# A change to a kernel

A Trainium2 kernel in raw Bass. Each change is traced through the code before it is run; then its result is given, and at the end why.

## The inputs

From the reference program:

~~~python
kernel_name = 'mk_decoder_preln_d1_seqx_r2_e27f69'
~~~

The reference program's inputs, by name, type and shape:

~~~text
x: float32 [2, 2048, 512]
ctx_768: float32 [2, 77, 384]
L0_attn_Wq: float32 [512, 512]
L0_attn_Wk: float32 [512, 512]
L0_attn_Wv: float32 [512, 512]
L0_attn_Wo_w: float32 [512, 512]
L0_attn_Wo_b: float32 [512]
L0_attn_span_w: float32 [512, 16]
L0_attn_span_b: float32 [16]
L0_xattn_Wq: float32 [512, 1024]
L0_xattn_Wk: float32 [384, 1024]
L0_xattn_Wv: float32 [384, 1024]
L0_xattn_Wout: float32 [1024, 512]
L0_xattn_bout: float32 [512]
L0_ffn_slot_query: float32 [1, 16, 512]
L0_ffn_d_Wq: float32 [512, 512]
L0_ffn_d_Wk: float32 [512, 512]
L0_ffn_d_Wv: float32 [512, 512]
L0_ffn_d_Wo: float32 [512, 512]
L0_ffn_d_bq: float32 [512]
L0_ffn_d_bk: float32 [512]
L0_ffn_d_bv: float32 [512]
L0_ffn_d_bo: float32 [512]
L0_ffn_c_Wq: float32 [512, 512]
L0_ffn_c_Wk: float32 [512, 512]
L0_ffn_c_Wv: float32 [512, 512]
L0_ffn_c_Wo: float32 [512, 512]
L0_ffn_c_bq: float32 [512]
L0_ffn_c_bk: float32 [512]
L0_ffn_c_bv: float32 [512]
L0_ffn_c_bo: float32 [512]
L0_ffn_e_ln_g: float32 [16, 512]
L0_ffn_e_ln_b: float32 [16, 512]
L0_ffn_e_W1: float32 [16, 512, 2048]
L0_ffn_e_b1: float32 [16, 2048]
L0_ffn_e_Wg: float32 [16, 512, 2048]
L0_ffn_e_bg: float32 [16, 2048]
L0_ffn_e_W2: float32 [16, 2048, 512]
L0_ffn_e_b2: float32 [16, 512]
~~~

## The kernel

This version passes the check below. Parts that the changes do not touch are left out, as marked.

~~~python
from contextlib import ExitStack
import concourse.bass as bass
from concourse import mybir
F32 = mybir.dt.float32
F32R = mybir.dt.float32r
BF16 = mybir.dt.bfloat16
I32 = mybir.dt.int32
ALU = mybir.AluOpType
ACT = mybir.ActivationFunctionType
AX = mybir.AxisListType
P = 128
B, T, D = 2, 2048, 512
KD = D // P
BLK = 512
NT = BLK // P
NBLK = B * T // BLK
BPB = T // BLK
EPS = 1e-5
HG, HPG, DH = 4, 4, 32
H = HG * HPG
# ... lines 21 to 24 left out
def identity(pool, tile, zeroed, ready):
    pool.memset(tile[:, :], 0.0).then_inc(zeroed, 1)
    pool.wait_ge(zeroed, 1)
    pool.affine_select(out=tile[:, :], in_=tile[:, :], compare_op=ALU.not_equal, fill=1.0,
                       base=0, pattern=[[-1, P]], channel_multiplier=1).then_inc(ready, 1)
# ... lines 30 to 45 left out
assert sum(len(at) for at in UNITS_AFTER.values()) == EARLY
# ... lines 47 to 51 left out
def project_self_attention(nc, sem, x, Wq, Wk, Wv, span_w, span_b, q_hi, q_lo, k_hi, k_lo, v_sc, z_sc,
# ... lines 53 to 56 left out
    with ExitStack() as ctx:
        sb = lambda name, shape, dt: ctx.enter_context(nc.sbuf_tensor(name, shape, dt))
        ps = lambda name, shape, dt: ctx.enter_context(nc.psum_tensor(name, shape, dt))
# ... lines 60 to 83 left out
        zeroed = sem("A_zeroed")
        ident_ready = sem("A_ident_ready")
# ... lines 86 to 109 left out
        made = sem("A_made")
# ... lines 111 to 121 left out
        def _(sp):
# ... lines 123 to 130 left out
            def transfers(i, final):
                for u in range(2):
# ... lines 133 to 149 left out
                    for n, (dst_hi, dst_lo) in enumerate(((q_hi, q_lo), (k_hi, k_lo))):
                        sp.wait_ge(lo_ready, (blk + 1) * LOS + (n + 1) * KD)
                        carry(sp, sp_carried)
                        at = slice(n * KD, (n + 1) * KD)
# ... lines 154 to 393 left out
def self_attention(nc, sem, q_hi, q_lo, k_hi, k_lo, v_sc, z_sc, a_sc, ident, identb, later_k, later_q, kh, qh, mx, mm_early):
    ITS = B * HG
    ROWS = HPG * NT
    with ExitStack() as ctx:
        sb = lambda name, shape, dt: ctx.enter_context(nc.sbuf_tensor(name, shape, dt))
        ps = lambda name, shape, dt: ctx.enter_context(nc.psum_tensor(name, shape, dt))
        ones = sb("B_ones", [P, DH], F32)
# ... lines 401 to 420 left out
        made = sem("B_made")
# ... lines 422 to 441 left out
        mixed = sem("B_mixed")
# ... lines 443 to 558 left out
        def _(dve):
# ... lines 560 to 599 left out
            def invert(it, qb, half):
                dve.wait_ge(den_out, it * BPB + qb + 2)
                at = slice(half * BLK // 2, (half + 1) * BLK // 2)
# ... lines 603 to 701 left out
        def _(pe):
# ... lines 703 to 741 left out
            def mix(it, f):
                w0 = width(f)
                qb, kb = FLAT[f]
                first, final = kb == 0, kb == NT * (qb + 1) - 1
                if kb == NT * qb:
                    pe.wait_ge(v_loaded[qb], 16 * (it + 1))
                if first:
                    pe.wait_ge(den_out, it * BPB + qb + 1)
                pe.wait_ge(exp_ready, it * HPG * STEPS + HPG * (f + 1) + SBANKS)
                for h in range(HPG):
                    cols = slice(h * DH, (h + 1) * DH)
                    nc.tensor.matmul(pD[cols, w0:], tiny[:, :], e[:, f % SLOTS_E, h, w0:],
                                     start=first, stop=False, tile_position=(0, h * DH))
                pe.wait_ge(masked, it * STEPS + f + 1)
                pe.wait_ge(masked_last, it * STEPS + f + 1)
                for h in range(HPG):
                    cols = slice(h * DH, (h + 1) * DH)
                    nc.tensor.matmul(pD[cols, w0:], ones[:, :], em[:, f % SLOTS_EM, h, w0:],
                                     start=False, stop=final, tile_position=(0, h * DH))
                if first:
                    pe.wait_ge(num_out, it * BPB + qb + 1)
                for h in range(HPG):
                    cols = slice(h * DH, (h + 1) * DH)
                    last = nc.tensor.matmul(pN[cols, w0:], v[:, kb, cols], em[:, f % SLOTS_EM, h, w0:],
                                            start=first, stop=final, tile_position=(0, h * DH))
                last.then_inc(mixed, 1)
# ... lines 768 to 791 left out
XH, XDH = 8, 128
CL, CD = 77, 384
KC = CD // P
KEYS = B * CL
# ... lines 796 to 802 left out
NS = 16
HS = H * NS
MS = HS // P
TILES = B * T // P
# ... lines 807 to 817 left out
def fold_weights(nc, sem, spare, ctx768, Wq, Wk, Wv, Wout, bout, slot_query, d_Wq, d_Wk, d_bq, d_bk,
                 wkx_hi, wkx_lo, vwo_hi, vwo_lo, dqk, dqb, early, wo_parts, x, a_sc, Wo, Wo_b, bias_loaded, tile_loaded, aT_loaded):
    with ExitStack() as ctx:
        sb = lambda name, shape, dt: ctx.enter_context(nc.sbuf_tensor(name, shape, dt))
# ... lines 822 to 826 left out
        ident = sb("W_ident", [P, P], F32)
# ... lines 828 to 830 left out
        sq, bo = early[0:NS, 6 * D:7 * D], early[0:1, 7 * D:8 * D]
# ... lines 832 to 841 left out
        vT = sb("W_vT", [P, XH, KEYS], F32)
# ... lines 843 to 847 left out
        bank = [ctx.enter_context(nc.psum_tensor(f"W_bank{n}", [P, BLK], F32)) for n in range(8)]
        zeroed = sem("W_zeroed")
        ident_ready = sem("W_ident_ready")
# ... lines 851 to 857 left out
        made = sem("W_made")
# ... lines 859 to 873 left out
        nth = {name: n for n, name in enumerate(names)}
        split = [name for name in names if name[0] in ("wkx", "vw")]
# ... lines 876 to 881 left out
        def split_halves(name):
            o = bank[nth[name] % 8]
            if name[0] == "wkx":
                _, k, g = name
                h0, h1 = GROUPS[g]
                at = slice(h0 * KEYS, h1 * KEYS)
# ... lines 888 to 971 left out
        def _(pe):
            def into(name):
                n = nth[name]
                if n >= 8:
                    wait_taken(pe, names[n - 8])
                return bank[n % 8]
# ... lines 978 to 1012 left out
            for t in range(XT):
# ... lines 1014 to 1016 left out
                else:
                    for j in range(HPG):
                        h = (t - XH) * HPG + j
                        last = nc.tensor.matmul(o[j * DH:(j + 1) * DH, :], vtail[:, h, :], wo[:, h, :], start=True, stop=(h > 0),
                                                tile_position=(0, j * DH))
# ... lines 1022 to 1058 left out
LAG_B, LAG_C, LAG_D = 1, 2, 3
def ticks(eng, body):
# ... lines 1061 to 1065 left out
            body(i, j, lambda t: True)
    for n in range(TILES, TILES + LAG_D):
# ... lines 1068 to 1079 stand in the diff
        room = spare.rearrange("p m t -> p (m t)")
        take = lambda n, size: room[:, n * D:n * D + size]
        wob, xin, aT = rooms_in(spare)
# ... lines 1083 to 1088 left out
        heads = small[:, 20:20 + 3 * XH].rearrange("p (n h) -> p n h", h=XH)
        nmx, total = heads[:, 0, :], heads[:, 1:3, :]
# ... lines 1091 to 1097 left out
        pA = ps("C_pA", [P, BLK], F32)
# ... lines 1099 to 1104 left out
        zeroed = sem("C_zeroed")
        ident_ready = sem("C_ident_ready")
# ... lines 1107 to 1127 left out
        xT_lo_ready = sem("C_xT_lo_ready")
        out_ready = sem("C_out_ready")
# ... lines 1130 to 1135 stand in the diff
        TP = [range(k, min(k + NT, XT)) for k in range(0, XT, NT)]
        NP = len(TP)
# ... lines 1138 to 1140 left out
        def _(sp):
            def load_at(i, j):
                load_token_tile(sp, xin, aT, x, a_sc, tile_loaded, aT_loaded, i % NBLK, j)
            def tick(i, j, valid):
# ... lines 1145 to 1152 left out
                if valid(c):
                    sp.wait_ge(xn_ready[1], c + 1)
                    sp.dma_start(x2_sc[c], x2[:, j % 2, :]).then_inc(stored[j % 2], 16)
                    sp.dma_start(xn_sc[c], xn3[:, j % 2, :]).then_inc(stored[j % 2], 16)
                if valid(d):
                    s = (j + 1) % 2
                    sp.wait_ge(xT_ready[1], d + 1)
                    sp.dma_start(xT_sc[d], xn3T[:, s, :, :]).then_inc(storedT[s], 16)
# ... lines 1161 to 1164 left out
            for j in range(NT):
                sp.wait_ge(tile_loaded[j], 16 * (NBLK + (j < 2)))
            for j in range(2):
                sp.wait_ge(aT_loaded[j], 16 * (TILES // 2 + 1))
# ... lines 1169 to 1174 stand in the diff
            pool.memset(tails[:, 0, 0:1], 1.0).then_inc(zeroed, 1)
            pool.wait_ge(zeroed, 4)
            pool.wait_ge(bias_loaded, 16)
# ... lines 1178 to 1180 left out
            def tick(i, j, valid):
                n = NT * i + j
                a, b, c = n, n - LAG_B, n - LAG_C
                if valid(a):
                    pool.wait_ge(tile_loaded[j], 16 * (i + 1))
# ... lines 1186 to 1200 left out
        def _(dve):
# ... lines 1202 to 1213 left out
            def probT_low(c, j, g):
# ... lines 1215 to 1217 left out
                at = slice(TP[g][0], TP[g][-1] + 1)
                nc.vector.tensor_tensor(probT_lo[:, j % 2, at, :], turned_prob(j, g),
                                        probT_hi[:, j % 2, at, :].bitcast(F32), ALU.subtract).then_inc(probT_lo_ready, 1)
            def split_outputs(t, j):
                dve.wait_ge(aT_rounded, t + 1)
                nc.vector.tensor_tensor(aT_lo[:, :, :], aT[:, j % 2, :, :], aT_hi[:, :, :].bitcast(F32),
# ... lines 1224 to 1230 stand in the diff
                    dve.wait_ge(score_ready, b + 1)
                    for g, (h0, h1) in enumerate(GROUPS):
                        last = nc.vector.tensor_reduce(nmx[:, h0:h1], pS[:, g, 0:(h1 - h0) * KEYS].rearrange("p (h c) -> p h c", c=KEYS),
                                                       AX.X, ALU.max)
# ... lines 1235 to 1240 left out
                if valid(a):
                    dve.wait_ge(projected, a + 1)
                    dve.wait_ge(xb_ready, a + 1)
                    nc.vector.tensor_tensor(xin[:, j, :], pA[:, :], xin[:, j, :], ALU.add).then_inc(x1_ready, 1)
                    dve.wait_ge(x1_ready, a + 1)
                    layer_norm(0, a, xin[:, j, :], xn2[:, :], lambda: at_least(dve, turned[0], a))
                if valid(b):
                    s = (j + 1) % 2
                    dve.wait_ge(exp_ready, b + 1)
                    at_least(dve, prob_ready, b)
# ... lines 1251 to 1256 stand in the diff
                    nc.vector.tensor_tensor(xn2T_lo[:, j % 2, :, :], pX[:, :].rearrange("p (k q) -> p k q", k=KD),
                                            xn2T_hi[:, j % 2, :, :].bitcast(F32), ALU.subtract).then_inc(xT_lo_ready, 1)
                if valid(a + 1) and valid(a):
                    split_outputs(a + 1, j + 1)
                if valid(c):
# ... lines 1262 to 1265 left out
                    nc.vector.tensor_tensor(x2[:, s, :], pO[:, :], xin[:, (j + NT - LAG_C) % NT, :], ALU.add).then_inc(x2_ready, 1)
# ... lines 1267 to 1270 left out
        def _(act):
            def probT_out(c, j, g):
# ... lines 1273 to 1275 left out
                at = slice(TP[g][0], TP[g][-1] + 1)
# ... lines 1277 to 1319 left out
        def _(pe):
# ... lines 1321 to 1342 left out
            def tick(i, j, valid):
# ... lines 1344 to 1358 left out
                if valid(a):
                    pe.wait_ge(aT_split, a + 1)
                    at_least(pe, x1_ready, a)
                    at_least(pe, slot_taken, upto(a - LAG_D, TILES))
                    for g in range(HG):
                        for part, (ap, wp) in enumerate(((aT_hi, wo_hi), (aT_lo, wo_hi), (aT_hi, wo_lo))):
                            last = nc.tensor.matmul(pA[:, :], ap[:, g, :], wp[:, g, :], start=(g == 0 and part == 0),
                                                    stop=(g == HG - 1 and part == 2))
                    last.then_inc(projected, 1)
                if valid(d):
                    pe.wait_ge(xn_ready[1], d + 1)
                    pe.wait_ge(xT_lo_ready, upto(d + LAG_D))
# ... lines 1371 to 1375 left out
                if valid(d):
                    pe.wait_ge(xT_ready[1], d + 1)
                    pe.wait_ge(x1_ready, upto(d + LAG_D + 1))
# ... lines 1379 to 1390 left out
F = 2048
CF = F // BLK
R = B * NS
PIECES = 2 * KD + CF
DT = B * T // NS
DTT = DT // P
def load_expert(eng, ring, loaded, e, W1, Wg, W2, pieces):
    for n in pieces:
# ... lines 1399 to 1402 left out
        else:
            c = n - 2 * KD
            src = W2[e, c * BLK:(c + 1) * BLK, :].rearrange("(p j) n -> p (j n)", p=P)
            dst = ring[:, n, :]
        eng.dma_start(dst, src).then_inc(loaded[n], 16)
# ... lines 1408 to 1423 stand in the diff
        diag = sb("D_diag", [P, B, HS], F32)
        total = sb("D_total", [P, B, HS], F32)
        sinv = sb("D_sinv", [P, B, MS], F32)
        un = sb("D_un", [P, B, MS, D], F32)
        uT = sb("D_uT", [P, KD, H, B, NS], F32)
# ... lines 1429 to 1434 left out
        oaT = sb("D_oaT", [P, KD, R], F32)
# ... lines 1436 to 1440 left out
        brow = sb("D_brow", [NS * CF, 2, BLK], F32)
# ... lines 1442 to 1454 stand in the diff
        exp_ready = sem("D_exp_ready")
        total_ready = sem("D_total_ready")
        inv_ready = sem("D_inv_ready")
        made = sem("D_made")
        taken = sem("D_taken")
        mixed = sem("D_mixed")
        un_ready = sem("D_un_ready")
        step = sem("D_step")
        var_ready = sem("D_var_ready")
# ... lines 1464 to 1470 stand in the diff
            def tokens(n):
                sp.dma_start(xn[:, n % 2, :, :], xn_sc[n * CH:(n + 1) * CH].rearrange("t p d -> p t d")).then_inc(xn_loaded[n % 2], 16)
            tokens(0)
            tokens(1)
            for n, src in enumerate((b1, bg)):
                sp.dma_start(brow[:, n, :], src.rearrange("e (c f) -> (e c) f", c=CF)).then_inc(bias_loaded, 16)
# ... lines 1477 to 1482 left out
            sp.dma_start(wv[:, :, :], Wv.rearrange("(k p) n -> p k n", p=P)).then_inc(weights_loaded, 16)
            sp.dma_start(wo[:, :, :], Wo.rearrange("(k p) n -> p k n", p=P)).then_inc(weights_loaded, 16)
            ahead = PIECES - (CHUNKS - 2)
            load_expert(sp, ring, piece_loaded, 0, W1, Wg, W2, range(ahead))
            for n in range(2, CHUNKS):
                sp.wait_ge(mixed, n - 1)
                tokens(n)
                load_expert(sp, ring, piece_loaded, 0, W1, Wg, W2, [ahead + n - 2])
            sp.wait_ge(mixed, CHUNKS)
            sp.wait_ge(total_ready, B)
            load_second(sp, second, second_loaded, W1, range(KD - 1))
            sp.wait_ge(made, nth["out"] + 1)
# ... lines 1495 to 1504 stand in the diff
            nc.gpsimd.tensor_tensor(rstd[:, :], vare[:, :], power[0:R, :], ALU.pow).then_inc(rstd_ready, 1)
        @block.scalar
        def _(act):
            for n in range(CHUNKS):
# ... lines 1509 to 1513 left out
        def _(dve):
# ... lines 1515 to 1524 stand in the diff
                                        AX.X, ALU.max).then_inc(taken, 1)
                dve.wait_ge(taken, nth[("maxT", b)] + 1)
                nc.vector.tensor_tensor(top[:, b, :], smax[:, b, :], dqb[:, :], ALU.add).then_inc(max_step, 1)
                dve.wait_ge(max_step, 2 * b + 1)
                nc.vector.tensor_tensor(shift[:, b, :], dqb[:, :], top[:, b, :], ALU.subtract).then_inc(max_step, 1)
# ... lines 1530 to 1533 left out
            def shift_scores(b):
                row = bank[nth[("row", b)] % 4][:, 0:HS]
                dve.wait_ge(made, nth[("row", b)] + 1)
                for ch in range(NCH):
                    t = s[:, b, ch * CH:(ch + 1) * CH, :]
                    last = nc.vector.tensor_tensor(t, t, row.unsqueeze(1).broadcast_to([P, CH, HS]), ALU.add)
# ... lines 1540 to 1550 stand in the diff
                dve.wait_ge(made, nth[("bT", n)] + 1)
                nc.vector.tensor_copy(bT[:, n, :, :, :].rearrange("p e j c -> p j e c"),
                                      bank[nth[("bT", n)] % 4][:, 0:NT * NS * CF].rearrange("p (j e c) -> p j e c", j=NT, e=NS)
                                      ).then_inc(taken, 1)
# ... lines 1555 to 1569 stand in the diff
            dve.wait_ge(rows_loaded, 16 * 8)
# ... lines 1571 to 1577 stand in the diff
            nc.vector.bn_stats(stats[:, :], o[:, :]).then_inc(step, 1)
# ... lines 1579 to 1590 left out
        def _(pe):
            def into(name):
                n = nth[name]
                if n >= 4:
                    pe.wait_ge(taken, n - 3)
                return bank[n % 4]
            def mix(n):
                b, ch = divmod(n, NCH)
                pe.wait_ge(xn_loaded[n % 2], 16 * (n // 2 + 1))
                pe.wait_ge(exp_ready, n + 1)
                for t in range(CH):
                    for m in range(MS):
                        last = nc.tensor.matmul(pU[b * MS + m][:, :], s[:, b, ch * CH + t, m * P:(m + 1) * P], xn[:, n % 2, t, :],
# ... lines 1604 to 1610 stand in the diff
                last.then_inc(made, 1)
# ... lines 1612 to 1618 stand in the diff
            rows_of_shifts(1)
            pe.wait_ge(bias_loaded, 32)
            for n in range(2):
                out = into(("bT", n))
                rows = NS * CF
                for j in range(NT):
# ... lines 1625 to 1646 stand in the diff
            for h in range(H):
                for k in range(KD):
                    last = nc.tensor.matmul(out[0:R, h * DH:(h + 1) * DH], uT[:, k, h, :, :].rearrange("p b s -> p (b s)"),
                                            wv[:, k, h * DH:(h + 1) * DH], start=(k == 0), stop=(k == KD - 1))
            last.then_inc(made, 1)
            pe.wait_ge(taken, nth["heads"] + 1)
# ... lines 1653 to 1656 left out
            pe.wait_ge(taken, nth["oaT"] + 1)
# ... lines 1658 to 1667 left out
def combine_room(ring):
    weights = [ring[:, n, :].rearrange("p (k n) -> p k n", k=KD) for n in range(3)]
    tiles = ring[:, 3, :].rearrange("p (s n) -> p s n", n=D)
# ... lines 1671 to 1682 stand in the diff
        base = sb("E_base", [R, D], F32)
# ... lines 1684 to 1692 left out
        vT = sb("E_vT", [P, CF * NT, B, NS], F32)
# ... lines 1694 to 1696 left out
        pY = ps("E_pY", [P, BLK], F32)
        pQ = ps("E_pQ", [P, 2, 2, DT], F32)
# ... lines 1699 to 1705 stand in the diff
        q_made = sem("E_q_made")
# ... lines 1707 to 1713 left out
        v_clear = sem("E_v_clear")
# ... lines 1715 to 1721 left out
        def _(sp):
# ... lines 1723 to 1739 left out
            weights, tiles, bo, bias = combine_room(ring)
            sp.wait_ge(inner_made, 2 * NS - 1)
            for dst, src in zip(weights, (c_Wk, c_Wv, c_Wo)):
                sp.dma_start(dst, src.rearrange("(k p) n -> p k n", p=P)).then_inc(operands_loaded, 16)
            sp.wait_ge(inner_made, 2 * NS)
            for n, b in enumerate((c_bk, c_bv)):
                sp.dma_start(bias[:, n, :], b.rearrange("(g p) -> p g", p=P), allow_slow_non_contiguous=True).then_inc(operands_loaded, 16)
            sp.dma_start(bo, c_bo.partition_broadcast(P)).then_inc(operands_loaded, 16)
            for j in range(NT):
# ... lines 1749 to 1755 stand in the diff
            nc.gpsimd.tensor_tensor(base[:, :], o[:, :], rows[:, :], ALU.add).then_inc(zeroed, 1)
            with pool.Fori(1, NS) as e:
                pool.wait_ge(y_done, e)
                carry(pool, pool_carried)
# ... lines 1760 to 1766 stand in the diff
                for n in range(2):
                    last = nc.vector.tensor_tensor(
                        ug[:, n, :, :], pT[:, n, :].rearrange("p (q b s) -> p q b s", b=B, s=NS)[:, :, :, bass.ds(e, 1)].rearrange("p q b s -> p q (b s)"),
                        bT[:, n, :, :, :].rearrange("p e j c -> p (e j c)")[:, bass.ds(e * CF * NT, CF * NT)].unsqueeze(2).broadcast_to([P, CF * NT, B]),
# ... lines 1771 to 1775 left out
                nc.vector.reciprocal(sg[:, :, :, :], ex1[:, :, :, :]).then_inc(step, 1)
# ... lines 1777 to 1779 left out
                dve.wait_ge(v_clear, e + 1)
                nc.vector.tensor_tensor(vT[:, :, :, bass.ds(e, 1)].rearrange("p q b s -> p q (b s)"), si[:, 0, :, :], si[:, 1, :, :],
                                        ALU.mult).then_inc(v_ready, 1)
# ... lines 1783 to 1789 stand in the diff
            act.dma_start(cbq[:, :], c_bq.rearrange("(k p) -> p k", p=P), allow_slow_non_contiguous=True).then_inc(small_loaded, 16)
            act.dma_start(wq[:, :, :], c_Wq.rearrange("(k p) n -> p k n", p=P)).then_inc(small_loaded, 16)
            for u in range(2):
                act.dma_start(xq[:, u, :, :, :], xT_sc[u * DTT:(u + 1) * DTT].rearrange("t p k q -> p t k q")).then_inc(xq_loaded[u], 16)
# ... lines 1794 to 1800 left out
            with act.Fori(0, NS // 2) as i:
                for u in range(2):
# ... lines 1803 to 1811 left out
                    act.dma_start(xq[:, u, :, :, :], xT_sc[bass.ds((2 * i + 2 + u) % NS * DTT, DTT)].rearrange("t p k q -> p t k q")
                                  ).then_inc(xq_loaded[u], 16)
            for u in range(2):
# ... lines 1815 to 1826 stand in the diff
                    m = 2 * g + mm
# ... lines 1828 to 1831 left out
            def inner_products(e, n):
                at_least(pe, inner_taken, 2 * e)
                apart = n == 0 and isinstance(e, int) and e == 1
                if apart:
                    pe.wait_ge(second_loaded, 16 * KD)
                for k in range(KD):
                    piece = second[:, k, :] if apart else ring[:, n * KD + k, :]
                    if not apart:
                        pe.wait_ge(piece_loaded[n * KD + k], 16 * (e + (n == 1 or (isinstance(e, int) and e == 0))))
                    for c in range(CF):
                        last = nc.tensor.matmul(pI[c * R:(c + 1) * R, n, :], hT[:, k, :], piece[:, c * BLK:(c + 1) * BLK],
                                                start=(k == 0), stop=(k == KD - 1), tile_position=(0, c * R))
                last.then_inc(inner_made, 1)
            def pair(i):
                for u in range(2):
# ... lines 1847 to 1852 stand in the diff
                    at_least(pe, ug_ready, e)
# ... lines 1854 to 1861 left out
                    for c in range(CF):
                        pe.wait_ge(piece_loaded[2 * KD + c], 16 * (e + 1))
                    for j in range(NT):
                        for c in range(CF):
                            last = nc.tensor.matmul(pY[c * R:(c + 1) * R, :], vT[:, j * CF + c, :, :].rearrange("p b s -> p (b s)"),
                                                    ring[:, 2 * KD + c, j * D:(j + 1) * D], start=False, stop=False,
                                                    tile_position=(0, c * R), skip_group_check=True)
# ... lines 1869 to 1872 left out
            for c in range(CF):
                last = nc.tensor.matmul(pY[c * R:(c + 1) * R, :], zero[:, 0:R], zero[:, :], start=False, stop=True,
                                        tile_position=(0, c * R), skip_group_check=True)
            last.then_inc(y_done, 1)
            pe.wait_ge(y_copied, 1)
            pe.wait_ge(fold_ready, 1)
# ... lines 1879 to 1890 stand in the diff
        fold = sb("F_fold", [P, 2, R], F32)
# ... lines 1892 to 1898 left out
        total = sb("F_total", [P, H], F32)
# ... lines 1900 to 1906 left out
        pS = ps("F_pS", [P, 2, BLK], F32)
# ... lines 1908 to 1914 stand in the diff
        kv_made = sem("F_kv_made")
# ... lines 1916 to 1937 left out
        def _(sp):
            def load_at(t, j):
                sp.dma_start(x2[:, j, :], x2_sc[t]).then_inc(tile_loaded[j], 16)
# ... lines 1941 to 1951 left out
            for j in range(NT):
# ... lines 1953 to 1959 stand in the diff
            dve.wait_ge(o2_turned, 1)
# ... lines 1961 to 1967 stand in the diff
                for h in range(HPG):
                    rows = slice(h * DH, (h + 1) * DH)
# ... lines 1970 to 2010 left out
        def _(act):
# ... lines 2012 to 2033 left out
                                         ).then_inc(probT_ready, 1)
# ... lines 2035 to 2041 stand in the diff
            pe.wait_ge(o2T_ready, 1)
            pe.wait_ge(operands_loaded, TAKEN)
# ... lines 2044 to 2093 left out
def decoder_layer(nc, names, args):
    a = dict(zip(names, args))
    out = args[-1]
    def phase(program, *operands):
        taken = []
        def sem(name):
            taken.append(nc.alloc_semaphore(name))
            return taken[-1]
        program(nc, sem, *operands)
        nc.clear_and_free_semaphores(taken)
        nc.all_engine_barrier()
    dram = lambda name, *shape: nc.dram_tensor(name, shape, F32, kind="Internal").ap()
    heads = (NBLK, HG, P, BLK)
# ... lines 2107 to 2109 left out
    a_sc = dram("a_sc", *heads)
    x2_sc = dram("x2_sc", TILES, P, D)
    xn_sc = dram("xn_sc", TILES, P, D)
    xT_sc = dram("xT_sc", TILES, P, KD, P)
    attn = lambda name: a["L0_attn_" + name]
    xattn = lambda name: a["L0_xattn_" + name]
    ffn = lambda name: a["L0_ffn_" + name]
    with ExitStack() as both:
        sb = lambda name, shape, dt: both.enter_context(nc.sbuf_tensor(name, shape, dt))
        ident = sb("ident", [P, P], F32)
# ... lines 2120 to 2122 left out
        with nc.sbuf_tensor("weights", [P, 2, KD, D], F32) as weights:
            pass
        kh, qh = [sb(name, [P, BPB, BLK], F32R) for name in ("kh", "qh")]
        phase(project_self_attention, a["x"], attn("Wq"), attn("Wk"), attn("Wv"), attn("span_w"), attn("span_b"),
                               q_hi, q_lo, k_hi, k_lo, v_sc, z_sc, weights, ident, *triangles, kh, qh, mx, mm_early)
        phase(self_attention, q_hi, q_lo, k_hi, k_lo, v_sc, z_sc, a_sc, ident, *triangles, kh, qh, mx, mm_early)
    with ExitStack() as ffn_memory:
# ... lines 2130 to 2135 stand in the diff
            dqk, small = slots[:, 0:KD * HS].rearrange("p (k n) -> p k n", k=KD), slots[:, KD * HS:]
            split = [folded.enter_context(nc.sbuf_tensor(name, shape, F32R))
                     for name, shape in (("wkx_hi", [P, KD, XK]), ("wkx_lo", [P, KD, XK]), ("vwo_hi", [P, XT, D]), ("vwo_lo", [P, XT, D]))]
            with nc.sbuf_tensor("early", [P, 2 * HG * D], F32) as early:
                pass
            wo_parts = folded.enter_context(nc.sbuf_tensor("wo_parts", [P, 2 * HG * D], F32R))
            bias_loaded = nc.alloc_semaphore("bias_loaded")
            token_tile_loaded = [nc.alloc_semaphore(f"token_tile_loaded{s}") for s in range(NT)]
            aT_loaded = [nc.alloc_semaphore(f"aT_loaded{s}") for s in range(2)]
# ... lines 2145 to 2151 stand in the diff
            sb = lambda name, shape: expert_memory.enter_context(nc.sbuf_tensor(name, shape, F32))
            ring = sb("ring", [P, PIECES, F])
            o = sb("o", [R, D])
            hT = sb("hT", [P, KD, R])
            bT = sb("bT", [P, 2, NS, NT, CF])
            piece_loaded = [nc.alloc_semaphore(f"piece_loaded{n}") for n in range(PIECES)]
# ... lines 2158 to 2170 stand in the diff
        "L0_attn_Wk",
        "L0_attn_Wv",
# ... lines 2173 to 2206 left out
def kernel(**inputs):
# ... lines 2208 to 2213 left out
    for name in _INS:
        a = _np.ascontiguousarray(inputs[name])
        arrays[f"in_{name}_dram"] = a
        args.append(nc.dram_tensor(f"in_{name}_dram", a.shape, _mybir.dt.from_np(a.dtype), kind="ExternalInput").ap())
    args.append(nc.dram_tensor("out_0_dram", (2, 2048, 512), _mybir.dt.float32, kind="ExternalOutput").ap())
# ... lines 2219 to 2221 left out
~~~

## The check

Each version is built for the chip and then run in the instruction-level simulator with its race detector on. The run must end, and the outputs must be finite and agree with the reference within bounds. A version can fail by a data race, a semaphore race, a deadlock, NaN or inf, wrong values, a read of memory that it has not written, or a refusal by the build. The simulator fills memory that was never written with NaN and refuses most reads of bytes that still belong to an earlier tile.

## Change 1, to the kernel above

~~~diff
--- before.py
+++ after.py
@@ -1068,12 +1068,11 @@
         body(n // NT, n % NT, there)
 def upto(value, most=TILES):
     return min(value, most) if isinstance(value, int) else value
-def cross_attention(nc, sem, x, a_sc, wo_parts, bias_loaded, tile_loaded, aT_loaded, wkx_hi, wkx_lo, vwo_hi, vwo_lo, dqk, small, spare, x2_sc, xn_sc, xT_sc, s_sc):
+def cross_attention(nc, sem, x, a_sc, wo_parts, bias_loaded, tile_loaded, aT_loaded, wkx_hi, wkx_lo, vwo_hi, vwo_lo, dqk, small, spare, ident, rmax, x2_sc, xn_sc, xT_sc, s_sc):
     with ExitStack() as ctx:
         sb = lambda name, shape, dt: ctx.enter_context(nc.sbuf_tensor(name, shape, dt))
         ps = lambda name, shape, dt: ctx.enter_context(nc.psum_tensor(name, shape, dt))
         scores_of = s_sc.rearrange("p m t -> p (m t)")
-        ident = sb("C_ident", [P, P], F32)
         wo_hi, wo_lo = (wo_parts[:, r * HG * D:(r + 1) * HG * D].rearrange("p (g n) -> p g n", n=D) for r in range(2))
         aT_hi = sb("C_aT_hi", [P, HG, P], F32R)
         aT_lo = sb("C_aT_lo", [P, HG, P], F32R)
@@ -1130,6 +1129,7 @@
         x2_ready = sem("C_x2_ready")
         slot_ready = sem("C_slot_ready")
         slot_taken = sem("C_slot_taken")
+        rmax_ready = sem("C_rmax_ready")
         stored = [sem(f"C_stored{s}") for s in range(2)]
         storedT = [sem(f"C_storedT{s}") for s in range(2)]
         block = ctx.enter_context(nc.Block())
@@ -1169,6 +1169,7 @@
         @block.gpsimd
         def _(pool):
             identity(pool, ident, zeroed, ident_ready)
+            pool.memset(rmax[:, :, :], -3.0e38).then_inc(rmax_ready, 1)
             pool.memset(power[:, :], -0.5).then_inc(zeroed, 1)
             pool.memset(tails[:, :, 0:TAIL], 0.0).then_inc(zeroed, 1)
             pool.wait_ge(zeroed, 3)
@@ -1224,7 +1225,7 @@
                                         ALU.subtract).then_inc(aT_split, 1)
             def tick(i, j, valid):
                 n = NT * i + j
-                a, b, c = n, n - LAG_B, n - LAG_C
+                a, b, c, d = n, n - LAG_B, n - LAG_C, n - LAG_D
                 if isinstance(n, int) and n == 0:
                     split_outputs(0, 0)
                 if valid(b):
@@ -1251,6 +1252,11 @@
                     nc.vector.reciprocal(total[:, s, :], total[:, s, :]).then_inc(inv_ready, 1)
                 if valid(c):
                     probT_low(c, j, 2)
+                if valid(d):
+                    at = rmax[:, d // TB, :] if isinstance(d, int) else rmax[:, bass.ds(d // TB, 1), :].rearrange("p b n -> p (b n)")
+                    dve.wait_ge(slot_taken, d + 1)
+                    dve.wait_ge(rmax_ready, d + 1)
+                    nc.vector.tensor_tensor(at, scores_of[:, bass.ds(d * HS, HS)], at, ALU.max).then_inc(rmax_ready, 1)
                 if valid(a):
                     dve.wait_ge(xT_ready[0], a + 1)
                     at_least(dve, score_ready, a - 1)
@@ -1408,16 +1414,14 @@
 def load_second(eng, second, loaded, W1, pieces):
     for k in pieces:
         eng.dma_start(second[:, k, :], W1[1, k * P:(k + 1) * P, :]).then_inc(loaded, 16)
-def dispatch(nc, sem, s_sc, dqb, spare, xn_sc, slot_query, Wv, bv, Wo, bo, ln_g, ln_b, b1, bg, W1, Wg, W2, ring, piece_loaded, second, second_loaded, o, hT, bT):
+def dispatch(nc, sem, s_sc, dqb, ident, rmax, spare, xn_sc, slot_query, Wv, bv, Wo, bo, ln_g, ln_b, b1, bg, W1, Wg, W2, ring, piece_loaded, second, second_loaded, o, hT, bT):
     with ExitStack() as ctx:
         sb = lambda name, shape, dt: ctx.enter_context(nc.sbuf_tensor(name, shape, dt))
         CH = 4
         NCH = TB // CH
         CHUNKS = B * NCH
-        ident = sb("D_ident", [P, P], F32)
         power = sb("D_power", [P, 1], F32)
         ones = sb("D_ones", [P, P], F32)
-        rmax = sb("D_rmax", [P, B, HS], F32)
         smax = sb("D_smax", [P, B, MS], F32)
         top = sb("D_top", [P, B, MS], F32)
         shift = sb("D_shift", [P, B, MS], F32)
@@ -1442,13 +1446,11 @@
         bank = [ctx.enter_context(nc.psum_tensor(f"D_bank{n}", [P, BLK], F32)) for n in range(4)]
         pU = [ctx.enter_context(nc.psum_tensor(f"D_pU{n}", [P, BLK], F32)) for n in range(4)]
         zeroed = sem("D_zeroed")
-        ident_ready = sem("D_ident_ready")
         ones_ready = sem("D_ones_ready")
         xn_loaded = [sem(f"D_xn_loaded{s}") for s in range(2)]
         rows_loaded = sem("D_rows_loaded")
         weights_loaded = sem("D_weights_loaded")
         bias_loaded = sem("D_bias_loaded")
-        tile_max = sem("D_tile_max")
         max_step = sem("D_max_step")
         diag_ready = sem("D_diag_ready")
         shifted = sem("D_shifted")
@@ -1464,7 +1466,7 @@
         rstd_ready = sem("D_rstd_ready")
         block = ctx.enter_context(nc.Block())
         names = ([(kind, b) for b in range(B) for kind in ("maxT", "row")] + [("bT", n) for n in range(2)]
-                 + ["den"] + [("uT", b, m) for b in range(B) for m in range(MS)] + ["heads", "oaT", "out", "hT"])
+                 + [name for b in range(B) for name in (("den", b), ("uT", b, 0), ("uT", b, 1))] + ["heads", "oaT", "out", "hT"])
         nth = {name: n for n, name in enumerate(names)}
         @block.sync
         def _(sp):
@@ -1495,10 +1497,9 @@
             load_second(sp, second, second_loaded, W1, [KD - 1])
         @block.gpsimd
         def _(pool):
-            identity(pool, ident, zeroed, ident_ready)
             pool.memset(ones[:, :], 1.0).then_inc(ones_ready, 1)
             pool.memset(power[:, :], -0.5).then_inc(zeroed, 1)
-            pool.wait_ge(zeroed, 2)
+            pool.wait_ge(zeroed, 1)
             pool.wait_ge(rows_loaded, 16 * 8)
             nc.gpsimd.tensor_tensor(rows[:, 0, :], rows[:, 0, :], rows[:, 1, :], ALU.add).then_inc(zeroed, 1)
             pool.wait_ge(var_ready, 1)
@@ -1515,10 +1516,6 @@
             def take(name, dst, src):
                 dve.wait_ge(made, nth[name] + 1)
                 nc.vector.tensor_copy(dst, src).then_inc(taken, 1)
-            def token_max(b):
-                for m in range(MS):
-                    at = slice(m * P, (m + 1) * P)
-                    nc.vector.tensor_reduce(rmax[:, b, at], s[:, b, :, at].rearrange("p t n -> p n t"), AX.X, ALU.max).then_inc(tile_max, 1)
             def shifts(b):
                 dve.wait_ge(made, nth[("maxT", b)] + 1)
                 nc.vector.tensor_reduce(smax[:, b, :], bank[nth[("maxT", b)] % 4][:, 0:HS].rearrange("p (m t) -> p m t", m=MS),
@@ -1540,11 +1537,8 @@
                     last.then_inc(shifted, 1)
                 dve.wait_ge(shifted, (b + 1) * NCH)
                 dve.sem_inc(taken, 1)
-            dve.wait_ge(ident_ready, 1)
-            token_max(0)
             shifts(0)
             shift_scores(0)
-            token_max(1)
             shifts(1)
             shift_scores(1)
             for n in range(2):
@@ -1555,15 +1549,14 @@
             for b in range(B):
                 dve.wait_ge(exp_ready, (b + 1) * NCH)
                 nc.vector.tensor_reduce(total[:, b, :], s[:, b, :, :].rearrange("p t n -> p n t"), AX.X, ALU.add).then_inc(total_ready, 1)
-            dve.wait_ge(made, nth["den"] + 1)
-            nc.vector.reciprocal(sinv[:, :, :], bank[nth["den"] % 4][:, 0:B * MS].rearrange("p (b m) -> p b m", b=B)).then_inc(taken, 1)
-            dve.wait_ge(taken, nth["den"] + 1)
-            dve.wait_ge(mixed, CHUNKS)
             for b in range(B):
+                dve.wait_ge(made, nth[("den", b)] + 1)
+                nc.vector.reciprocal(sinv[:, b, :], bank[nth[("den", b)] % 4][:, 0:MS]).then_inc(taken, 1)
+                dve.wait_ge(taken, nth[("den", b)] + 1)
+                dve.wait_ge(mixed, (b + 1) * NCH)
                 for m in range(MS):
                     nc.vector.tensor_scalar(un[:, b, m, :], pU[b * MS + m][:, :], sinv[:, b, m:m + 1], None, ALU.mult
                                             ).then_inc(un_ready, 1)
-            for b in range(B):
                 for m in range(MS):
                     take(("uT", b, m), uT[:, :, m * H // MS:(m + 1) * H // MS, b, :],
                          bank[nth[("uT", b, m)] % 4][:, :].rearrange("p (k h s) -> p k h s", k=KD, s=NS))
@@ -1571,7 +1564,7 @@
             dve.wait_ge(made, nth["heads"] + 1)
             nc.vector.tensor_tensor(oa[:, :], bank[nth["heads"] % 4][0:R, :], rows[:, 2, :], ALU.add).then_inc(taken, 1)
             take("oaT", oaT[:, :, :], bank[nth["oaT"] % 4][:, 0:KD * R].rearrange("p (k r) -> p k r", k=KD))
-            dve.wait_ge(zeroed, 3)
+            dve.wait_ge(zeroed, 2)
             dve.wait_ge(made, nth["out"] + 1)
             nc.vector.tensor_tensor(o[:, :], bank[nth["out"] % 4][0:R, :], rows[:, 0, :], ALU.add).then_inc(taken, 1)
             dve.wait_ge(taken, nth["out"] + 1)
@@ -1604,7 +1597,6 @@
                                                 start=(ch == 0 and t == 0), stop=(ch == NCH - 1 and t == CH - 1))
                 last.then_inc(mixed, 1)
             def rows_of_shifts(b):
-                pe.wait_ge(tile_max, (b + 1) * MS)
                 out = into(("maxT", b))
                 for m in range(MS):
                     last = nc.tensor.transpose(out[:, m * P:(m + 1) * P], rmax[:, b, m * P:(m + 1) * P], ident[:, :])
@@ -1612,7 +1604,19 @@
                 pe.wait_ge(diag_ready, b + 1)
                 out = into(("row", b))
                 nc.tensor.matmul(out[:, 0:HS], ones[:, :], diag[:, b, :], start=True, stop=True).then_inc(made, 1)
-            pe.wait_ge(ident_ready, 1)
+            def denominators(b):
+                pe.wait_ge(total_ready, b + 1)
+                out = into(("den", b))
+                for m in range(MS):
+                    last = nc.tensor.matmul(out[:, m:m + 1], total[:, b, m * P:(m + 1) * P], ones[:, 0:1], start=True, stop=True)
+                last.then_inc(made, 1)
+            def turn_mixed(b):
+                for m in range(MS):
+                    pe.wait_ge(un_ready, b * MS + m + 1)
+                    out = into(("uT", b, m))
+                    for k in range(KD):
+                        last = nc.tensor.transpose(out[:, k * P:(k + 1) * P], un[:, b, m, k * P:(k + 1) * P], ident[:, :])
+                    last.then_inc(made, 1)
             pe.wait_ge(ones_ready, 1)
             rows_of_shifts(0)
             mix(0)
@@ -1625,22 +1629,14 @@
                     last = nc.tensor.transpose(out[:, j * rows:(j + 1) * rows], brow[:, n, :].rearrange("r (p j) -> r j p", j=NT)[:, j, :],
                                                ident[0:rows, 0:rows])
                 last.then_inc(made, 1)
-            for n in range(1, CHUNKS):
+            for n in range(1, CHUNKS - 2):
                 mix(n)
-            pe.wait_ge(total_ready, B)
-            out = into("den")
-            for b in range(B):
-                for m in range(MS):
-                    last = nc.tensor.matmul(out[:, b * MS + m:b * MS + m + 1], total[:, b, m * P:(m + 1) * P], ones[:, 0:1],
-                                            start=True, stop=True)
-            last.then_inc(made, 1)
-            for b in range(B):
-                for m in range(MS):
-                    pe.wait_ge(un_ready, b * MS + m + 1)
-                    out = into(("uT", b, m))
-                    for k in range(KD):
-                        last = nc.tensor.transpose(out[:, k * P:(k + 1) * P], un[:, b, m, k * P:(k + 1) * P], ident[:, :])
-                    last.then_inc(made, 1)
+            denominators(0)
+            mix(CHUNKS - 2)
+            turn_mixed(0)
+            mix(CHUNKS - 1)
+            denominators(1)
+            turn_mixed(1)
             pe.wait_ge(taken, nth[("uT", B - 1, MS - 1)] + 1)
             pe.wait_ge(weights_loaded, 32)
             out = into("heads")
@@ -1671,12 +1667,11 @@
     bo = ring[:, 4, 0:D]
     bias = ring[:, 4, D:D + 2 * HG].rearrange("p (n g) -> p n g", n=2)
     return weights, tiles, bo, bias
-def experts(nc, sem, W1, Wg, W2, b2, xT_sc, c_Wq, c_bq, ring, piece_loaded, second, second_loaded, o, hT, bT, qc, o2, c_Wk, c_bk, c_Wv, c_bv, c_Wo, c_bo,
+def experts(nc, sem, ident, W1, Wg, W2, b2, xT_sc, c_Wq, c_bq, ring, piece_loaded, second, second_loaded, o, hT, bT, qc, o2, c_Wk, c_bk, c_Wv, c_bv, c_Wo, c_bo,
             x2_sc, operands_loaded, tile_loaded):
     with ExitStack() as ctx:
         sb = lambda name, shape, dt: ctx.enter_context(nc.sbuf_tensor(name, shape, dt))
         ps = lambda name, shape, dt: ctx.enter_context(nc.psum_tensor(name, shape, dt))
-        ident = sb("E_ident", [P, P], F32)
         fold = sb("E_fold", [P, R], F32)
         zero = sb("E_zero", [P, BLK], F32)
         rows = sb("E_rows", [R, D], F32)
@@ -1699,7 +1694,6 @@
         pool_carried = sem("E_pool_carried")
         sp_carried = sem("E_sp_carried")
         zeroed = sem("E_zeroed")
-        ident_ready = sem("E_ident_ready")
         fold_ready = sem("E_fold_ready")
         small_loaded = sem("E_small_loaded")
         xq_loaded = [sem(f"E_xq_loaded{s}") for s in range(2)]
@@ -1749,7 +1743,6 @@
                 sp.dma_start(tiles[:, j, :], x2_sc[j]).then_inc(tile_loaded[j], 16)
         @block.gpsimd
         def _(pool):
-            identity(pool, ident, zeroed, ident_ready)
             pool.memset(zero[:, :], 0.0).then_inc(zeroed, 1)
             pool.memset(vT[:, :, :, :], 0.0).then_inc(v_clear, 1)
             pool.wait_ge(small_loaded, 16 * 4)
@@ -1760,7 +1753,6 @@
                 pool.memset(vT[:, :, :, :], 0.0).then_inc(v_clear, 1)
         @block.vector
         def _(dve):
-            dve.wait_ge(ident_ready, 1)
             nc.vector.tensor_reduce(fold[:, :], ident[:, :].rearrange("p (c r) -> p r c", r=R), AX.X, ALU.add).then_inc(fold_ready, 1)
             with dve.Fori(0, NS) as e:
                 dve.wait_ge(turned, e + 1)
@@ -1783,7 +1775,7 @@
             dve.wait_ge(y_done, NS + 1)
             nc.vector.tensor_copy(ysb[:, :], pY[:, :]).then_inc(y_copied, 1)
             dve.wait_ge(y_sum, 1)
-            dve.wait_ge(zeroed, 3)
+            dve.wait_ge(zeroed, 2)
             nc.vector.tensor_tensor(o2[:, :], pI[0:R, 0, :], base[:, :], ALU.add).then_inc(o2_ready, 1)
         @block.scalar
         def _(act):
@@ -1815,12 +1807,12 @@
                 act.wait_ge(xq_loaded[u], 16 * (NS // 2 + 1))
         @block.tensor
         def _(pe):
-            pe.wait_ge(ident_ready, 1)
-            pe.wait_ge(zeroed, 2)
-            pe.wait_ge(v_clear, 1)
-            for c in range(CF):
-                nc.tensor.matmul(pY[c * R:(c + 1) * R, :], vT[:, 0, :, :].rearrange("p b s -> p (b s)"), zero[:, :], start=True, stop=False,
-                                 tile_position=(0, c * R), skip_group_check=True)
+            def clear_sums():
+                pe.wait_ge(zeroed, 1)
+                pe.wait_ge(v_clear, 1)
+                for c in range(CF):
+                    nc.tensor.matmul(pY[c * R:(c + 1) * R, :], vT[:, 0, :, :].rearrange("p b s -> p (b s)"), zero[:, :], start=True, stop=False,
+                                     tile_position=(0, c * R), skip_group_check=True)
             def queries(u, e, g):
                 at_least(pe, q_taken, 2 * e)
                 for mm in range(2):
@@ -1847,6 +1839,8 @@
                     e = 2 * i + u
                     for n in range(2):
                         inner_products(e, n)
+                    if isinstance(e, int) and e == 0:
+                        clear_sums()
                     pe.wait_ge(small_loaded, 64)
                     pe.wait_ge(xq_loaded[u], 16 * (i + 1))
                     queries(u, e, 0)
@@ -1879,12 +1873,11 @@
             nc.tensor.matmul(pI[0:R, 0, :], fold[:, :], ysb[:, :], start=True, stop=True).then_inc(y_sum, 1)
 CSCALE = 1.0 / DH ** 0.5
 TB = T // P
-def combine(nc, sem, o2, qc, ring, operands_loaded, tile_loaded, x2_sc, out):
+def combine(nc, sem, ident, o2, qc, ring, operands_loaded, tile_loaded, x2_sc, out):
     RT = R // B
     with ExitStack() as ctx:
         sb = lambda name, shape, dt: ctx.enter_context(nc.sbuf_tensor(name, shape, dt))
         ps = lambda name, shape, dt: ctx.enter_context(nc.psum_tensor(name, shape, dt))
-        ident = sb("F_ident", [P, P], F32)
         (wk, wv, wo), x2, bo, bias = combine_room(ring)
         o2T = sb("F_o2T", [P, KD, R], F32)
         kv = sb("F_kv", [P, D], F32)
@@ -1908,7 +1901,6 @@
         pO = ps("F_pO", [P, 2, BLK], F32)
         sp_carried = sem("F_sp_carried")
         zeroed = sem("F_zeroed")
-        ident_ready = sem("F_ident_ready")
         o2_turned = sem("F_o2_turned")
         o2T_ready = sem("F_o2T_ready")
         fold_ready = sem("F_fold_ready")
@@ -1953,7 +1945,6 @@
                 sp.wait_ge(tile_loaded[j], 16 * (TILES // NT + 1))
         @block.gpsimd
         def _(pool):
-            identity(pool, ident, zeroed, ident_ready)
             pool.memset(bd[:, :, :, :, :, :], 0.0).then_inc(zeroed, 1)
         @block.vector
         def _(dve):
@@ -1961,7 +1952,7 @@
             nc.vector.tensor_copy(o2T[:, :, :], pV[:, 0:KD * R].rearrange("p (k r) -> p k r", k=KD)).then_inc(o2T_ready, 1)
             nc.vector.tensor_reduce(fold[:, :, :], ident[:, :].rearrange("p (n c r) -> p n r c", n=2, r=R), AX.X, ALU.add
                                     ).then_inc(fold_ready, 1)
-            dve.wait_ge(zeroed, 2)
+            dve.wait_ge(zeroed, 1)
             dve.wait_ge(operands_loaded, TAKEN)
             dve.wait_ge(kv_turned, 1)
             for n in (1, 0):
@@ -2035,7 +2026,6 @@
             ticks(act, tick)
         @block.tensor
         def _(pe):
-            pe.wait_ge(ident_ready, 1)
             for k in range(KD):
                 last = nc.tensor.transpose(pV[:, k * R:(k + 1) * R], o2[:, k * P:(k + 1) * P], ident[0:R, 0:R])
             last.then_inc(o2_turned, 1)
@@ -2130,6 +2120,8 @@
         qc = ffn_memory.enter_context(nc.sbuf_tensor("qc", [P, KD, B * T], F32))
         slot_scores, spare = qc[:, 0:MS, :], qc[:, MS:, :]
         dqb = ffn_memory.enter_context(nc.sbuf_tensor("dqb", [P, MS], F32))
+        ident2 = ffn_memory.enter_context(nc.sbuf_tensor("ident2", [P, P], F32))
+        rmax = ffn_memory.enter_context(nc.sbuf_tensor("rmax", [P, B, HS], F32))
         with ExitStack() as folded:
             sb = lambda name, shape: folded.enter_context(nc.sbuf_tensor(name, shape, F32))
             slots = sb("slots", [P, KD * HS + SMALL])
@@ -2145,7 +2137,7 @@
             phase(fold_weights, qc, a["ctx_768"], xattn("Wq"), xattn("Wk"), xattn("Wv"), xattn("Wout"), xattn("bout"), ffn("slot_query"),
                          ffn("d_Wq"), ffn("d_Wk"), ffn("d_bq"), ffn("d_bk"), *split, dqk, dqb,
                          early, wo_parts, a["x"], a_sc, attn("Wo_w"), attn("Wo_b"), bias_loaded, token_tile_loaded, aT_loaded)
-            phase(cross_attention, a["x"], a_sc, wo_parts, bias_loaded, token_tile_loaded, aT_loaded, *split, dqk, small, spare,
+            phase(cross_attention, a["x"], a_sc, wo_parts, bias_loaded, token_tile_loaded, aT_loaded, *split, dqk, small, spare, ident2, rmax,
                             x2_sc, xn_sc, xT_sc, slot_scores)
         o2 = ffn_memory.enter_context(nc.sbuf_tensor("o2", [R, D], F32))
         with ExitStack() as expert_memory:
@@ -2158,13 +2150,13 @@
             second, second_loaded = qc[:, :, B * T // 2:], nc.alloc_semaphore("second_loaded")
             operands_loaded = nc.alloc_semaphore("operands_loaded")
             tile_loaded = [nc.alloc_semaphore(f"tile_loaded{s}") for s in range(NT)]
-            phase(dispatch, slot_scores, dqb, spare, xn_sc, ffn("slot_query"), ffn("d_Wv"), ffn("d_bv"), ffn("d_Wo"), ffn("d_bo"),
+            phase(dispatch, slot_scores, dqb, ident2, rmax, spare, xn_sc, ffn("slot_query"), ffn("d_Wv"), ffn("d_bv"), ffn("d_Wo"), ffn("d_bo"),
                      ffn("e_ln_g"), ffn("e_ln_b"), ffn("e_b1"), ffn("e_bg"), ffn("e_W1"), ffn("e_Wg"), ffn("e_W2"),
                      ring, piece_loaded, second, second_loaded, o, hT, bT)
-            phase(experts, ffn("e_W1"), ffn("e_Wg"), ffn("e_W2"), ffn("e_b2"), xT_sc, ffn("c_Wq"), ffn("c_bq"),
+            phase(experts, ident2, ffn("e_W1"), ffn("e_Wg"), ffn("e_W2"), ffn("e_b2"), xT_sc, ffn("c_Wq"), ffn("c_bq"),
                     ring, piece_loaded, second, second_loaded, o, hT, bT, qc, o2, ffn("c_Wk"), ffn("c_bk"), ffn("c_Wv"), ffn("c_bv"), ffn("c_Wo"), ffn("c_bo"),
                     x2_sc, operands_loaded, tile_loaded)
-            phase(combine, o2, qc, ring, operands_loaded, tile_loaded, x2_sc, out)
+            phase(combine, ident2, o2, qc, ring, operands_loaded, tile_loaded, x2_sc, out)
 _INS = ["x",
         "ctx_768",
         "L0_attn_Wq",
~~~

### Trace

1. Hunks in order.
 - `cross_attention`: takes `ident` and `rmax`; `C_ident` goes; semaphore `C_rmax_ready` appears. Pool memsets `rmax` to -3.0e38. The DVE tick gains `d` and a max of scores tile `d` into `rmax`.
 - `dispatch`: `D_ident`, `D_rmax`, `ident_ready`, `tile_max` and `token_max` go. `zeroed` counts drop by one. `"den"` splits into `("den", b)`, interleaved with `uT`. PE and DVE tails are reordered.
 - `experts`: `E_ident` goes, `zeroed` drops by one, and the `pY` clearing moves into `clear_sums` after the first inner products.
 - `combine`: `F_ident` goes, `zeroed` drops by one.
 - `decoder_layer`: `ident2` and `rmax` are allocated in `ffn_memory`.

2. Who writes `ident2` and `rmax` before they are read? `identity(pool, ident, zeroed, ident_ready)` stays in `cross_attention` and now fills `ident2`. `rmax` gets its memset there. Both live in `ffn_memory`, outside `folded` and `expert_memory`, so later allocations cannot take their bytes. `fold_weights` keeps its own `W_ident`. Each phase ends with `nc.all_engine_barrier()`, which orders these writes before `dispatch`.

3. Cross-attention pool counts. Identity memset gives `zeroed` 1, power 2, tails 3, `wait_ge(zeroed, 3)`, then 4 and its wait. The new memset increments only `rmax_ready`, so nothing shifts.

4. `rmax_ready`: the memset gives 1. At `d=0` the wait is 1, and only the pool can have posted. At `d=17` the wait is 18, the memset plus 17 maxes. At `d=31` the wait is 32. Each wait needs every earlier increment, which also orders the DVE read-after-write on `rmax`.

5. Is `slot_taken >= d+1` the right evidence that tile `d` of the scores is written? PE reuses `pA` on `at_least(pe, slot_taken, upto(a - LAG_D, TILES))`, which is `d` tiles, so the count is one per tile. The increment line is left out. The old DVE tick had no `d`, and GpSimd cannot read PSUM, so the evacuation fits ACT; the new wait is the needed cross-engine one.

6. Can this wait lock the ring? In tick `n`, PE issues slot matmuls only after `pe.wait_ge(x1_ready, upto(d + LAG_D + 1))`, which is `n+1`. That increment comes from DVE in the same tick. In the printed lines the DVE order is: score max for `b`, then the first `valid(a)` block with `.then_inc(x1_ready, 1)` and `layer_norm(0, ...)`, reciprocal, `probT_low(c, j, 2)`, then the new block. So `x1_ready` for `a` is issued before the stop.
 - First trip `n=3, d=0`: PE needs 4, and DVE has posted 4.
 - Middle `n=20, d=17`: needs 21, posted.
 - Last `n=34, d=31`: needs `upto(35)=32`, posted in tick 31.

7. Other PE conditions before the slot matmul: `xT_lo_ready` at `upto(d + LAG_D)` = `n` comes from DVE ticks before `n`. `xn_ready[1] >= d+1` belongs to stage `c` of tick `n-1`. `aT_split >= a+1` comes from `split_outputs(a+1, ...)` of tick `n-1`. None depends on DVE work after the new block in tick `n`. ACT's tick body is left out, so its internal order cannot be checked; printed waits show no reverse edge.

8. Addresses and legality. `scores_of` is [128, 8192]; `d*HS` reaches 31*256+256 = 8192. `d // TB` is 0 for 0..15 and 1 for 16..31, matching the old `s[:, b, t, n]` split. `TB` is a module name read at call time. In the rolled part `d = 4i+j-3` is positive. Both inputs are F32 in SBUF and start at partition 0, so no differing quadrants. The output equals an input element for element. The Trainium skill gives `tensor_tensor` no 2-port mode, so this overlap is not split in halves. -3.0e38 is representable in F32 and loses to any real score.

9. Dispatch indices: maxT0 0, row0 1, maxT1 2, row1 3, bT0 4, bT1 5, den0 6, uT00 7, uT01 8, den1 9, uT10 10, uT11 11, heads 12, oaT 13, out 14, hT 15. PE order follows that, and so does DVE's `taken` order: den0, uT00, uT01, den1, uT10, uT11. Bank reuse: den0 takes bank 2 at `taken>=3` (maxT1 read); uT00 bank 3 at 4 (row1); uT01 bank 0 at 5; den1 bank 1 at 6; uT10 bank 2 at 7 (den0). All sound.

10. Deadlock in the reordered tail? `NCH=4`, `CHUNKS=8`. PE: mix 1..5, den0, mix 6, uT0, mix 7, den1, uT1. DVE posts `total_ready` 1 and 2 on `exp_ready` 4 and 8 before reading den0. The printed part of exp shows no need for den. DVE then needs `made>=7` and `mixed>=4`, already issued by PE. `un_ready` 1 and 2 release `turn_mixed(0)`. DVE takes uT00 and uT01 at made 8 and 9, then den1 at made 10, `mixed>=8`. No cycle.

11. Early reading of `pU[0]` and `pU[1]` while PE mixes chunks 6 and 7: those write `pU[2]` and `pU[3]`, separate banks. The skill's collision rule concerns the same bank and quadrant, so it does not apply. `den` matmuls with `start=True` clear bits only in their own bank, and each column is a single complete matmul. `mixed>=4` orders the last b=0 accumulation before the read; `taken>=7` and `>=10` order `sinv` before use.

12. Removed dispatch waits: `ident_ready` and `tile_max` guarded tensors now finished a phase earlier. `zeroed`: power 1, wait 1, rows add 2, DVE waits 2. SP still waits `mixed` 8 and `total_ready` 2 before overwriting the scores with `second`.

13. Experts: zero memset makes `zeroed` 1, base add 2; `clear_sums` waits 1, DVE's end waits 2. Could DVE write `vT` for e=0 while the moved clearing reads it? DVE's body begins `dve.wait_ge(turned, e + 1)`, and the printed PE order puts `clear_sums` right after the inner products, ahead of queries and the `at_least(pe, ug_ready, e)` line. The `turned` increment itself is left out; turning the queries' companion `pI` results can only follow. The skill says matmuls complete in program order, so `turned` 1 implies the clearing is done. It also precedes the first `start=False` into `pY`. `v_clear>=1` makes `vT` zero, hence no NaN.

14. `e == 0` must be an int for `clear_sums` to be issued: `inner_products` already distinguishes int `e==0` and `e==1`, implying a static first pair; the call itself is not printed.

15. Combine: bd memset is `zeroed` 1 and DVE waits 1. PE transposes `o2` with `ident2`, both complete before the barrier. Space grows 2560 bytes per partition in folding and 2048 in cross-attention, experts and combine; dispatch is unchanged. Totals cannot be formed from the printed lines.

16. No fault found. The riskiest new access is DVE's read of scores tile `d` inside the tick; `slot_taken >= d+1` closes its data side, and placement after the `x1_ready` increment closes its liveness. The residue is ACT's hidden order and the space total. The forecast is a pass.

Verdict before the run: it passes the check (chance of passing: 85 in 100).

### Result

The version passed the check.

## Why change 1 passed

A near version failed with a data race:

~~~text
PsumBankConflict: PSUM bank conflict (core 0): DVE READ(C_pA) and the earlier Activation READ(C_pA) both use PSUM bank 0, partitions 0-31, and nothing orders them: the earlier instruction is Activation instruction #1590 and engine DVE is only synchronized with Activation instructions through #1589.
Prior Instruction I-9574 : ACT Activation wait:S[C_slot_ready]>=1 out=[dt.float32@qc_set:[[16384, 128], [1, 256]]] in=[dt.float32@C_pA_set:[[512, 128], [1, 256]], 0, 1, 0] func=ActivationFunctionType.Copy  update:S[C_slot_taken]++1
[cut]
~~~

From that version to this one:

~~~diff
--- before.py
+++ after.py
@@ -1255,7 +1255,7 @@
                 if valid(d):
                     at = rmax[:, d // TB, :] if isinstance(d, int) else rmax[:, bass.ds(d // TB, 1), :].rearrange("p b n -> p (b n)")
-                    dve.wait_ge(slot_ready, d + 1)
+                    dve.wait_ge(slot_taken, d + 1)
                     dve.wait_ge(rmax_ready, d + 1)
-                    nc.vector.tensor_tensor(at, pA[:, 0:HS], at, ALU.max).then_inc(rmax_ready, 1)
+                    nc.vector.tensor_tensor(at, scores_of[:, bass.ds(d * HS, HS)], at, ALU.max).then_inc(rmax_ready, 1)
                 if valid(a):
                     dve.wait_ge(xT_ready[0], a + 1)
@@ -1367,5 +1367,4 @@
                     at_least(pe, x1_ready, a)
                     at_least(pe, slot_taken, upto(a - LAG_D, TILES))
-                    pe.wait_ge(rmax_ready, (a - LAG_D if not isinstance(a, int) else max(a - LAG_D, 0)) + 1)
                     for g in range(HG):
                         for part, (ap, wp) in enumerate(((aT_hi, wo_hi), (aT_lo, wo_hi), (aT_hi, wo_lo))):
~~~

The riskiest point is where DVE gets the scores of tile `d`. This version reads the SBUF copy: `dve.wait_ge(slot_taken, d + 1)` stands before the `tensor_tensor` on `scores_of`. The message prints the ACT instruction: it waits for `C_slot_ready`, copies 256 columns of `C_pA` into `qc`, and increments `C_slot_taken`. That wait therefore orders the DVE read after the write of its bytes, and DVE no longer touches bank 0 for them.

The near version read `pA[:, 0:HS]` after `slot_ready`, the semaphore that also releases the ACT copy. Two reads of bank 0 then had no order. The message says so: DVE was synchronized only through Activation #1589, and #1590 is the copy. The added PE wait on `rmax_ready` protected the bank's next write but ordered nothing between the two readers.

The rule comes from the message and agrees with the PSUM skill page: ScalarE and VectorE may not access one bank and quadrant together, reads included. The page measures wrong data and an error for this on trn2; the near version on a chip is not run.

The remaining DVE read of `pA`, behind `projected`, is ordered after the earlier ACT copies because PE first waits for `slot_taken`. Liveness holds because `x1_ready` for `a` is incremented before the new wait, so PE's wait for `n+1` is met.

The trace in hindsight. The forecast was right. Steps 5 to 7 decided it: the data wait, then its place after the `x1_ready` increment. No step's conclusion is false, but step 11 is wrong in one detail: `turn_mixed(0)` waits for `un_ready` 1 and 2 before PE issues `mix(CHUNKS - 1)`, so DVE's reads of `pU[0]` and `pU[1]` can overlap chunk 6 but not chunk 7.

Step 5 inferred the ACT copy because its increment line was left out; the message now prints that copy. Step 7 rested on ACT's hidden tick body, step 10 on the unprinted exp code, step 13 on the hidden `turned` increment, step 14 on the unprinted call, and step 15 left the space total open. The pass shows that no deadlock, race or refusal arises there in the simulator and build.

The trace never named the two-reader conflict on `C_pA` that reading SBUF avoids, though step 11 applied the same bank rule to `pU`.

To carry over. When a second engine is given a PSUM result that another engine already evacuates, check that the two reads of the bank are ordered, or that the new reader takes the SBUF copy behind the evacuation's completion semaphore. Then check that the new wait stands after every increment the evacuation's producers need.
